# Weight reloads of the mixer split into per-chunk DMAs spread over the iteration's slots, with the last output-projection weights loaded early into the query columns

A Trainium2 kernel in raw Bass, reviewed for correctness before it was run.

## The reference

~~~python
import numpy as np
import jax
import jax.numpy as jnp
def _softmax(x, axis=-1):
    return jax.nn.softmax(x, axis=axis)
def _gelu(x):
    return jax.nn.gelu(x, approximate=True)
def _silu(x):
    return jax.nn.silu(x)
def _sigmoid(x):
    return jax.nn.sigmoid(x)
def _layernorm(x, axis=-1, eps=1e-05):
    m = jnp.mean(x, axis=axis, keepdims=True)
    v = jnp.var(x, axis=axis, keepdims=True)
    return (x - m) / jnp.sqrt(v + eps)
def _scatter_add(tgt, idx, src, axis=0):
    return tgt.at[idx].add(src)
def _segment_sum(src, seg, n):
    return jax.ops.segment_sum(src, seg, n)
kernel_name = 'mk_xattn_ffn_d1_seqx_r4_145707'
def setup_inputs(seed: int=0):
    np.random.seed(seed)
    _w = jnp.asarray
    def _rec_inputs():
        import jax
        import jax.numpy as jnp
        _rk = jax.random.key(seed)
        x = -7.109e-05 + 0.9999 * jax.random.normal(jax.random.fold_in(_rk, 1), (4, 512, 512), jnp.float32)
        _lenS = 512 - jax.random.randint(jax.random.fold_in(_rk, 7), (4,), 0, max(1, 512 // 4) + 1, jnp.int32)
        _lenS2 = 512 - jax.random.randint(jax.random.fold_in(_rk, 8), (4,), 0, max(1, 512 // 4) + 1, jnp.int32)
        _ctx_2048P = jax.random.normal(jax.random.fold_in(_rk, 11), (4, 16, 512), jnp.float32)
        _ctx_2048c = jax.random.dirichlet(jax.random.fold_in(_rk, 511), 0.3 * jnp.ones((16,), jnp.float32), (4, 512))
        _ctx_2048t = jnp.einsum('bsk,bkd->bsd', _ctx_2048c, _ctx_2048P)
        _ctx_2048t = _ctx_2048t * jax.lax.rsqrt(jnp.mean(jnp.square(_ctx_2048t)) + 1e-12) * 0.953939
        ctx_2048 = -3.05549e-07 + 0.0199987 * (_ctx_2048t + 0.3 * jax.random.normal(jax.random.fold_in(_rk, 611), (4, 512, 512), jnp.float32))
        return (x, ctx_2048)
    x, ctx_2048 = _rec_inputs()
    def _L0_xattn_setup():
        import jax, jax.numpy as jnp
        import numpy as np
        FP8_MAX = 448.0
        ACT_EPS = 0.0001
        W_EPS = 1e-06
        BLK = 128
        def quant_dequant_act_1x128(x):
            E, M, K = x.shape
            xb = x.reshape(E, M, K // BLK, BLK)
            amax = jnp.max(jnp.abs(xb), axis=-1, keepdims=True)
            safe = jnp.maximum(amax, ACT_EPS)
            q = (xb * (FP8_MAX / safe)).astype(jnp.float8_e4m3fn)
            return (q.astype(jnp.float32) * (safe / FP8_MAX)).reshape(E, M, K)
        def quant_dequant_weight_128x128(w):
            E, N, K = w.shape
            wb = w.reshape(E, N // BLK, BLK, K // BLK, BLK)
            amax = jnp.max(jnp.abs(wb), axis=(2, 4), keepdims=True)
            safe = jnp.maximum(amax, W_EPS)
            q = (wb * (FP8_MAX / safe)).astype(jnp.float8_e4m3fn)
            return (q.astype(jnp.float32) * (safe / FP8_MAX)).reshape(E, N, K)
        key = jax.random.key(seed)
        kx, kw = jax.random.split(key)
        E, M, K, N = (8, 1024, 512, 512)
        x = jax.random.normal(kx, (E, M, K), dtype=jnp.float32)
        weight = jax.random.normal(kw, (E, N, K), dtype=jnp.float32) * 0.02
        return {'x': x, 'weight': weight}
    _L0_xattn_all = _L0_xattn_setup()
    _L0_xattn_in = {k: v for k, v in _L0_xattn_all.items() if k in ()}
    del _L0_xattn_all
    def _L0_ffn_setup():
        import jax, jax.numpy as jnp
        import numpy as np
        ROPE_THETA = 1000000.0
        TOP_K = 2
        def rmsnorm(x, w, eps=1e-06):
            xf = x.astype(jnp.float32)
            n = jax.lax.rsqrt(jnp.mean(xf * xf, axis=-1, keepdims=True) + eps)
            return (xf * n).astype(x.dtype) * w
        def rope_tables(seq_len, head_dim):
            freqs = 1.0 / ROPE_THETA ** (jnp.arange(0, head_dim, 2, dtype=jnp.float32) / head_dim)
            t = jnp.arange(seq_len, dtype=jnp.float32)
            f = jnp.outer(t, freqs)
            return (jnp.cos(f), jnp.sin(f))
        def apply_rope(x, cos, sin):
            half = x.shape[-1] // 2
            x1, x2 = (x[..., :half], x[..., half:])
            c = cos[None, None]
            s = sin[None, None]
            return jnp.concatenate([x1 * c - x2 * s, x2 * c + x1 * s], axis=-1)
        key = jax.random.key(seed)
        ks = jax.random.split(key, 8)
        B, S, D = (2, 512, 512)
        Hq, Hkv, hd = (16, 4, 128)
        E, I = (8, 352)
        sc = 0.02
        return {'hidden': jax.random.normal(ks[0], (B, S, D), jnp.float32), 'attn_norm_w': jnp.ones((D,), jnp.float32), 'q_w': jax.random.normal(ks[1], (Hq * hd, D), jnp.float32) * sc, 'k_w': jax.random.normal(ks[2], (Hkv * hd, D), jnp.float32) * sc, 'v_w': jax.random.normal(ks[3], (Hkv * hd, D), jnp.float32) * sc, 'o_w': jax.random.normal(ks[4], (D, Hq * hd), jnp.float32) * sc, 'q_norm_w': jnp.ones((hd,), jnp.float32), 'k_norm_w': jnp.ones((hd,), jnp.float32), 'ffn_norm_w': jnp.ones((D,), jnp.float32), 'gate_w': jax.random.normal(ks[5], (E, D), jnp.float32) * sc, 'wg': jax.random.normal(ks[6], (E, I, D), jnp.float32) * sc, 'wu': jax.random.normal(ks[7], (E, I, D), jnp.float32) * sc, 'wd': jax.random.normal(jax.random.fold_in(key, 99), (E, D, I), jnp.float32) * sc}
    _L0_ffn_all = _L0_ffn_setup()
    _L0_ffn_in = {k: v for k, v in _L0_ffn_all.items() if k in ('attn_norm_w', 'q_w', 'k_w', 'v_w', 'o_w', 'q_norm_w', 'k_norm_w', 'ffn_norm_w', 'gate_w', 'wg', 'wu', 'wd')}
    del _L0_ffn_all
    return {'x': x, 'ctx_2048': ctx_2048, 'L0_ffn_attn_norm_w': _L0_ffn_in['attn_norm_w'], 'L0_ffn_q_w': _L0_ffn_in['q_w'], 'L0_ffn_k_w': _L0_ffn_in['k_w'], 'L0_ffn_v_w': _L0_ffn_in['v_w'], 'L0_ffn_o_w': _L0_ffn_in['o_w'], 'L0_ffn_q_norm_w': _L0_ffn_in['q_norm_w'], 'L0_ffn_k_norm_w': _L0_ffn_in['k_norm_w'], 'L0_ffn_ffn_norm_w': _L0_ffn_in['ffn_norm_w'], 'L0_ffn_gate_w': _L0_ffn_in['gate_w'], 'L0_ffn_wg': _L0_ffn_in['wg'], 'L0_ffn_wu': _L0_ffn_in['wu'], 'L0_ffn_wd': _L0_ffn_in['wd']}
def reference(x, ctx_2048, L0_ffn_attn_norm_w, L0_ffn_q_w, L0_ffn_k_w, L0_ffn_v_w, L0_ffn_o_w, L0_ffn_q_norm_w, L0_ffn_k_norm_w, L0_ffn_ffn_norm_w, L0_ffn_gate_w, L0_ffn_wg, L0_ffn_wu, L0_ffn_wd):
    import jax
    import jax.numpy as jnp
    def _L0_xattn_ref(x, weight):
        import jax, jax.numpy as jnp
        import numpy as np
        FP8_MAX = 448.0
        ACT_EPS = 0.0001
        W_EPS = 1e-06
        BLK = 128
        def quant_dequant_act_1x128(x):
            E, M, K = x.shape
            xb = x.reshape(E, M, K // BLK, BLK)
            amax = jnp.max(jnp.abs(xb), axis=-1, keepdims=True)
            safe = jnp.maximum(amax, ACT_EPS)
            q = (xb * (FP8_MAX / safe)).astype(jnp.float8_e4m3fn)
            return (q.astype(jnp.float32) * (safe / FP8_MAX)).reshape(E, M, K)
        def quant_dequant_weight_128x128(w):
            E, N, K = w.shape
            wb = w.reshape(E, N // BLK, BLK, K // BLK, BLK)
            amax = jnp.max(jnp.abs(wb), axis=(2, 4), keepdims=True)
            safe = jnp.maximum(amax, W_EPS)
            q = (wb * (FP8_MAX / safe)).astype(jnp.float8_e4m3fn)
            return (q.astype(jnp.float32) * (safe / FP8_MAX)).reshape(E, N, K)
        xq = quant_dequant_act_1x128(x)
        wq = quant_dequant_weight_128x128(weight)
        return jnp.einsum('emk,enk->emn', xq, wq)
    def _L0_ffn_ref(hidden, attn_norm_w, q_w, k_w, v_w, o_w, q_norm_w, k_norm_w, ffn_norm_w, gate_w, wg, wu, wd):
        import jax, jax.numpy as jnp
        import numpy as np
        ROPE_THETA = 1000000.0
        TOP_K = 2
        def rmsnorm(x, w, eps=1e-06):
            xf = x.astype(jnp.float32)
            n = jax.lax.rsqrt(jnp.mean(xf * xf, axis=-1, keepdims=True) + eps)
            return (xf * n).astype(x.dtype) * w
        def rope_tables(seq_len, head_dim):
            freqs = 1.0 / ROPE_THETA ** (jnp.arange(0, head_dim, 2, dtype=jnp.float32) / head_dim)
            t = jnp.arange(seq_len, dtype=jnp.float32)
            f = jnp.outer(t, freqs)
            return (jnp.cos(f), jnp.sin(f))
        def apply_rope(x, cos, sin):
            half = x.shape[-1] // 2
            x1, x2 = (x[..., :half], x[..., half:])
            c = cos[None, None]
            s = sin[None, None]
            return jnp.concatenate([x1 * c - x2 * s, x2 * c + x1 * s], axis=-1)
        B, S, D = hidden.shape
        hd = q_norm_w.shape[0]
        Hq = q_w.shape[0] // hd
        Hkv = k_w.shape[0] // hd
        n_rep = Hq // Hkv
        h = rmsnorm(hidden, attn_norm_w)
        q = (h @ q_w.T).reshape(B, S, Hq, hd)
        k = (h @ k_w.T).reshape(B, S, Hkv, hd)
        v = (h @ v_w.T).reshape(B, S, Hkv, hd)
        q = rmsnorm(q, q_norm_w).transpose(0, 2, 1, 3)
        k = rmsnorm(k, k_norm_w).transpose(0, 2, 1, 3)
        v = v.transpose(0, 2, 1, 3)
        cos, sin = rope_tables(S, hd)
        q = apply_rope(q, cos, sin)
        k = apply_rope(k, cos, sin)
        k = jnp.repeat(k, n_rep, axis=1)
        v = jnp.repeat(v, n_rep, axis=1)
        scale = 1.0 / jnp.sqrt(jnp.float32(hd))
        scores = jnp.einsum('bhqd,bhkd->bhqk', q, k) * scale
        causal = jnp.tril(jnp.ones((S, S), bool))
        scores = jnp.where(causal[None, None], scores, jnp.finfo(scores.dtype).min)
        attn = jnp.einsum('bhqk,bhkd->bhqd', jax.nn.softmax(scores, axis=-1), v)
        attn = attn.transpose(0, 2, 1, 3).reshape(B, S, Hq * hd)
        hidden = hidden + attn @ o_w.T
        h2 = rmsnorm(hidden, ffn_norm_w)
        T = B * S
        E = gate_w.shape[0]
        tok = h2.reshape(T, D)
        probs = jax.nn.softmax(tok @ gate_w.T, axis=-1)
        topv, topi = jax.lax.top_k(probs, TOP_K)
        topw = topv / (jnp.sum(topv, axis=-1, keepdims=True) + 1e-09)
        combine = jnp.zeros((T, E), tok.dtype).at[jnp.arange(T)[:, None], topi].set(topw)
        eg = jnp.einsum('td,eid->eti', tok, wg)
        eu = jnp.einsum('td,eid->eti', tok, wu)
        eo = jnp.einsum('eti,edi->etd', jax.nn.silu(eg) * eu, wd)
        moe_out = jnp.einsum('te,etd->td', combine, eo).reshape(B, S, D)
        return hidden + moe_out
    x = x + _L0_xattn_ref(_layernorm(x, axis=-1), ctx_2048)
    x = x + _L0_ffn_ref(_layernorm(x, axis=-1), L0_ffn_attn_norm_w, L0_ffn_q_w, L0_ffn_k_w, L0_ffn_v_w, L0_ffn_o_w, L0_ffn_q_norm_w, L0_ffn_k_norm_w, L0_ffn_ffn_norm_w, L0_ffn_gate_w, L0_ffn_wg, L0_ffn_wu, L0_ffn_wd)
    return x
_drawn_inputs = setup_inputs
def setup_inputs(seed=0):
    import zlib
    import numpy as np
    out = dict(_drawn_inputs(seed))
    spreads = {'L0_ffn_attn_norm_w': (1.0, 0.6),
     'L0_ffn_q_norm_w': (1.0, 0.6),
     'L0_ffn_k_norm_w': (1.0, 0.6),
     'L0_ffn_ffn_norm_w': (1.0, 0.6)}
    factors = {'L0_ffn_gate_w': 4.244, 'L0_ffn_wg': 3.793, 'L0_ffn_wu': 3.727, 'L0_ffn_wd': 3.713}
    for name, (base, spread) in spreads.items():
        noise = np.random.default_rng([zlib.crc32(name.encode()), seed]).standard_normal(out[name].shape)
        drawn = base * np.exp(spread * noise) if base else spread * noise
        out[name] = jnp.asarray(drawn.astype(out[name].dtype))
    for name, factor in factors.items():
        out[name] = (out[name] * factor).astype(out[name].dtype)
    return out
~~~

## The kernel before

This version passed the check below.

Parts that the change does not touch are left out, as marked.

~~~python
import concourse.bass as bass
from concourse import mybir
from contextlib import ExitStack
F32 = mybir.dt.float32
F32R = mybir.dt.float32r
BF16 = mybir.dt.bfloat16
U32 = mybir.dt.uint32
I32 = mybir.dt.int32
ALU = mybir.AluOpType
ACT = mybir.ActivationFunctionType
AX = mybir.AxisListType
B, S, D = 4, 512, 512
P = 128
NT = B * S // P
TT = S // P
KC = D // P
HD = 128
HQ, HKV = 16, 4
G = HQ // HKV
E, I = 8, 352
IC = -(-I // P)
IP = IC * P
CH = 512
FP8_MAX = 448.0
RSQRT_MAGIC = float(0x5F3759DF)
EXPONENT_BITS = 0x7F800000
FP8_LEAST_NORMAL = 2.0 ** -6
FP8_ROUND = 1.5 * 2.0 ** 20
SPLITS = ((0, 0), (0, 1), (1, 0))
ROW = D + 3
# ... lines 31 to 49 left out
def build(nc, x, ctxT, w_attn, wqkvo, qn, kn, cos, sin, w_ffn, gate, wexp, ident_d, mask_d, dispf_d, disph_d, out):
    with ExitStack() as ctx:
        ident = ctx.enter_context(nc.sbuf_tensor("ident", [P, P], F32))
        logits = ctx.enter_context(nc.sbuf_tensor("logits", [P, NT, E], F32))
        wx_dram = nc.dram_tensor("wx_scratch", (E, 2, P, ECOLS), F32, kind="Internal").ap()
        row_dram = nc.dram_tensor("row_scratch", (B * S, ROW), F32, kind="Internal").ap()
        wcolf, extra = ctx.enter_context(nc.sbuf_tensor("wcolf", [P, KC], F32)), ctx.enter_context(nc.sbuf_tensor("extra", [P, NT, 3], F32))
        last_acc = ctx.enter_context(nc.sbuf_tensor("last_acc", [P, TT, D], F32))
        x2_saved, hid_added = ctx.enter_context(nc.semaphore("x2_saved")), ctx.enter_context(nc.semaphore("hid_added"))
        f_in, shifted, exped, weighed, extra_saved = (ctx.enter_context(nc.semaphore(n)) for n in ("dispf_in", "shifted", "exped", "weighed", "extra_saved"))
        mixer(nc, x, ctxT, w_attn, wqkvo, wexp, wx_dram, qn, kn, cos, sin, w_ffn, gate, ident_d, mask_d, dispf_d, ident, logits, wcolf, extra, last_acc, x2_saved, hid_added, f_in, shifted, exped, weighed, extra_saved,
              row_dram, out)
        we = ctx.enter_context(nc.sbuf_tensor("we", [P, RING_WE * 2 * ECOLS], F32R))
        ecum = ctx.enter_context(nc.sbuf_tensor("ecum", [P, E], I32))
        gu_in, dn_in = ([ctx.enter_context(nc.semaphore(f"{n}{i}")) for i in range(RING_WE)] for n in ("gu_in", "dn_in"))
# ... lines 65 to 71 left out
        idg, ids, eoff, eneed = (ctx.enter_context(nc.sbuf_tensor(n, [P, NTP], I32)) for n in ("idg", "ids", "eoff", "eneed"))
        first, second = (ctx.enter_context(nc.sbuf_tensor(n, [P, NTP], F32)) for n in ("first", "second"))
        xg = [ctx.enter_context(nc.sbuf_tensor(f"xg{i}", [P, ROW], F32)) for i in range(NG)]
        x_in = [ctx.enter_context(nc.semaphore(f"xg_in{i}")) for i in range(NG)]
        moe(nc, dispf_d, disph_d, load_expert, we, gu_in, dn_in, ident, logits, idg, ids, first, second, eoff, eneed, ecum, extra, xg, x_in, last_acc,
            x2_saved, hid_added, f_in, shifted, exped, weighed, extra_saved, row_dram, out)
FILL = {(0, 1): (('u', 4),),
        (0, 2): (('q', 0),),
        (0, 3): (('kv', 0), ('q', 1)),
        (1, 1): (('kv', 1),),
        (1, 2): (('q', 2),),
        (1, 3): (('kv', 2),),
        (2, 1): (('q', 3),),
        (2, 2): (('kv', 3),),
        (2, 3): (('o', 0), ('n', 0), ('o', 1)),
        (3, 1): (('m', 0), ('o', 2)),
        (3, 2): (('o', 3),),
        (3, 3): (('t', 0), ('t', 1), ('t', 2), ('t', 3))}
FRONT = ({(0, 1): (('cm', 0), ('cs', 0)),
# ... lines 91 to 117 left out
         {})
FRONT_FIRST = ({}, {}, {(3, 3): [("ht", 3)]}, {})
ROUTE = {(0, 1): (('rs', 0), ('rs', 1)),
         (1, 1): (('rs', 2),),
         (1, 2): (('rs', 3), ('rn', 0), ('rt', 0)),
         (1, 3): (('rl', 0),),
         (2, 2): (('rt', 1),),
         (2, 3): (('rl', 1), ('rt', 2)),
         (3, 1): (('rl', 2),),
         (3, 2): (('rt', 3),)}
ROUTE_FIRST = {(3, 3): [("rl", 3)]}
SPLIT_Q = {(2, 1): (('wq', 0), ('wq', 1), ('wq', 2)),
           (3, 1): (('wq', 3), ('wq', 4), ('wq', 5))}
SPLIT_O = {(0, 1): (('wo', 0),),
           (1, 1): (('wo', 1), ('wo', 2), ('wo', 3))}
SPLIT_E = [(0, 2), (0, 3), (1, 1), (1, 2), (1, 3), (2, 1), (2, 2), (2, 3), (3, 1), (3, 2)]
FIRST_E = 5
GU = 2 * I
ECOLS = KC * GU + IC * D
PIECES = [(k * GU + u * I, I, k) for k in range(KC) for u in range(2)] + [(KC * GU + n * IP, IP, None) for n in range(IC * D // IP)]
NPIECE = E * len(PIECES)
RING_E = 2
NIT = B * HKV
NORM_STEPS = 4
NEWTON_STEPS = 11
RING_X = 3
RING_W = 3
RAW = ([("q", j, c) for j in range(3) for c in range(6)] + [("o", 0, c) for c in range(G)] + [("q", 3, c) for c in range(6)]
       + [("o", j, c) for j in range(1, HKV) for c in range(G)])
NRAW = len(RAW)
RING_A = 6
LAG = 2
def need(engine, sem, count):
    if count > 0:
        engine.wait_ge(sem, count)
def units(it, h, place):
    b, g = divmod(it, HKV)
    slot = (h, place)
    if b + 1 < B:
        yield from FRONT_FIRST[g].get(slot, ())
    if g == HKV - 1 and b:
        yield from ROUTE_FIRST.get(slot, ())
    for kind, i in FILL.get(slot, ()):
        if (kind != "o" or it) and (it + 1 < NIT or kind in "ou"):
            yield kind, i
    if b + 1 < B:
        yield from FRONT[g].get(slot, ())
    if g == HKV - 1 and b:
        yield from ROUTE.get(slot, ())
    if it + 2 < HKV:
        yield from SPLIT_Q.get(slot, ())
    if 1 <= it <= HKV:
        yield from SPLIT_O.get(slot, ())
    if it >= FIRST_E and slot in SPLIT_E:
        m = (it - FIRST_E) * len(SPLIT_E) + SPLIT_E.index(slot)
        if m < NPIECE:
            yield "ew", m
def mixer(nc, x, ctxT, w_attn, wqkvo, wexp, wx_dram, qn, kn, cos, sin, w_ffn, gate_d, ident_d, mask_d, dispf_d, ident, logits, wcolf, extra, last_acc,
          x2_saved, hid_added, f_in, shifted, exped, weighed, extra_saved, row_dram, out):
    with ExitStack() as ctx:
        def sb(name, shape, dt=F32):
            return ctx.enter_context(nc.sbuf_tensor(name, shape, dt))
        def sem(name):
            return ctx.enter_context(nc.semaphore(name))
        NCH, QKV = 10, 6
        R = G * HD + HD
        H = HD // 2
        KEYS = [(q + 1) * P for q in range(TT)]
        P_AT = [sum(KEYS[:q]) for q in range(TT)]
        QS = [S - j * P for j in range(TT)]
        PT_AT = [sum(QS[:j]) for j in range(TT)]
        ws_dram = nc.dram_tensor("ws_scratch", (HKV, 2, P, NCH * CH), F32, kind="Internal").ap()
# ... lines 190 to 211 left out
        NB = KC * TT
# ... lines 213 to 231 left out
        bank = [ctx.enter_context(nc.psum_tensor(f"bank{i}", [P, S], F32)) for i in range(8)]
        AUX, SC, PT, PV = 2, 3, 5, 7
        TR = (PT, PT + 1, AUX, PT, AUX)
        FIRST_T, FIRST_P = (PT, PT + 1, AUX, PV), (0, 1, SC, SC + 1)
        const_in, table_in, table_step = sem("const_in"), sem("table_in"), sem("table_step")
        stage_in = [sem(f"stage_in{i}") for i in range(RING_W)]
        wq_in, wkv_in, wo_in = ([sem(f"{n}{i}") for i in range(2)] for n in ("wq_in", "wkv_in", "wo_in"))
        q_saved, kv_saved, o_saved = ([sem(f"{n}{i}") for i in range(2)] for n in ("q_saved", "kv_saved", "o_saved"))
        ehi_saved, elo_saved = [sem(f"ehi_saved{i}") for i in range(RING_E)], [sem(f"elo_saved{i}") for i in range(RING_W)]
        exp_hi, exp_lo = sem("exp_hi"), sem("exp_lo")
        wqkv_hi, wqkv_lo, wo_hi, wo_lo = sem("wqkv_hi"), sem("wqkv_lo"), sem("wo_hi"), sem("wo_lo")
        projq, projkv = sem("projq"), sem("projkv")
        q_squared, kv_squared = sem("q_squared"), sem("kv_squared")
        q_rotated, kv_rotated, rope_added, k_ready = sem("q_rotated"), sem("kv_rotated"), sem("rope_added"), sem("k_ready")
# ... lines 246 to 264 left out
        NF = NT - TT
        part = [cb[:, n, 0:NF * E].rearrange("p (t e) -> p t e", e=E) for n in range(KC)]
        pcol = [cb[:, n, 2 * NF * E:2 * NF * E + NF] for n in range(KC)]
        block = ctx.enter_context(nc.Block())
        def wqkv(j, i):
            return aT[i] if j == 0 else w[i]
        def wq(j, i, k):
            return wqkv(j, i)[:, k, :]
        def wkv(j, i, k):
            return wqkv(j, i)[:, KC + k // 2, (k % 2) * 2 * HD:(k % 2 + 1) * 2 * HD]
        def q_bank(j, t):
            return bank[0] if j else bank[(0, SC)[t % 2]]
        def kv_bank(j, t):
            return bank[1] if j else bank[(1, SC + 1)[t % 2]]
        def tr_bank(f, t):
            return bank[AUX] if f else bank[FIRST_T[t]]
        def wo(i, h):
            return w[i][:, QKV + h, :]
        def pieces(c):
            if c < KC:
                return ((slice(0, CH), wcol[:, c:c + 1]),)
            return tuple((slice(i * 2 * HD, (i + 1) * 2 * HD), wcol[:, 2 * (c - KC) + i:2 * (c - KC) + i + 1]) for i in range(2))
        @block.sync
        def _(sp):
            def load_x(f):
                if f >= RING_X:
                    sp.wait_ge(hid_added, 16 * (f - RING_X + 1))
                    sp.wait_ge(x2_saved, 16 * (f - RING_X + 1))
                    sp.wait_ge(squared, TT * (f - RING_X + 1))
                    sp.wait_ge(rt_done, TT * (f - RING_X + 1))
                for t in range(TT):
                    sp.dma_start(acc[f % RING_X][:, t, :], x[f * S + t * P:f * S + (t + 1) * P, :]).then_inc(x_in[t], 16)
            def load_ctx(f):
# ... lines 298 to 301 left out
            def load_raw(n):
                kind, j, c = RAW[n]
                if n >= RING_W:
                    old, oj, oc = RAW[n - RING_W]
                    if old == "q":
                        sp.wait_ge(wqkv_lo, QKV * oj + oc + 1)
                    else:
                        sp.wait_ge(wo_lo, G * oj + oc + 1)
                sp.dma_start(stage[n % RING_W], wqkvo[j, c if kind == "q" else QKV + c, :, :]).then_inc(stage_in[n % RING_W], 16)
            def load_exp(m):
                n = NRAW + m
                if m < RING_W:
                    sp.wait_ge(wo_lo, NIT - RING_W + m + 1)
                else:
                    sp.wait_ge(elo_saved[n % RING_W], 16 * ((m - RING_W) // RING_W + 1))
                e, (at, cols, _) = m // len(PIECES), PIECES[m % len(PIECES)]
                sp.dma_start(stage[n % RING_W][:, 0:cols], wexp[e, :, at:at + cols]).then_inc(stage_in[n % RING_W], 16)
            def save_exp(m):
                e, (at, cols, _) = m // len(PIECES), PIECES[m % len(PIECES)]
                sp.wait_ge(exp_hi, m + 1)
                sp.dma_start(wx_dram[e, 0, :, at:at + cols], ehi[m % RING_E][:, 0:cols].bitcast(F32)).then_inc(ehi_saved[m % RING_E], 16)
                sp.wait_ge(exp_lo, m + 1)
                sp.dma_start(wx_dram[e, 1, :, at:at + cols], stage[(NRAW + m) % RING_W][:, 0:cols]).then_inc(elo_saved[(NRAW + m) % RING_W], 16)
            def save_split(g, lo, hi, saved):
                for i in range(2):
                    sp.dma_start(ws_dram[g, i, :, lo * CH:hi * CH], (wqkv(g, i) if hi <= QKV else w[i])[:, lo:hi, :].rearrange("p c n -> p (c n)").bitcast(F32)).then_inc(saved[i], 16)
            def load_split(g, lo, hi, saved, landed):
                for i in range(2):
                    sp.wait_ge(saved[i], 16 * HKV if lo >= QKV else 16 * (HKV - 1))
                    if g == 0 and hi <= QKV:
                        sp.wait_ge(first_saved[i], 32)
                    sp.dma_start(w[i][:, lo:hi, :].rearrange("p c n -> p (c n)").bitcast(F32), ws_dram[g, i, :, lo * CH:hi * CH]).then_inc(landed[i], 16)
            def load_q(j):
                sp.wait_ge(projq, TT * j)
                load_split(j % HKV, 0, KC, q_saved, wq_in)
            def load_kv(j):
                sp.wait_ge(projkv, TT * j)
                load_split(j % HKV, KC, QKV, kv_saved, wkv_in)
            def load_o(j):
                sp.wait_ge(o_done, TT * j)
                load_split(j % HKV, QKV, NCH, o_saved, wo_in)
            def save_qkv(j):
                sp.wait_ge(wqkv_lo, QKV * (j + 1))
                save_split(j, 0, KC, q_saved if j else first_saved)
                save_split(j, KC, QKV, kv_saved if j else first_saved)
            def save_o(j):
                sp.wait_ge(wo_lo, G * (j + 1))
                save_split(j, QKV, NCH, o_saved)
            def save_x1(f):
                for t in range(TT):
                    sp.wait_ge(x1_ready, TT * f + t + 1)
                    sp.dma_start(out[f * S + t * P:f * S + (t + 1) * P, :], acc[f % RING_X][:, t, :]).then_inc(x1_saved, 16)
            def save_x2(rb):
                sp.wait_ge(o_added, TT * HKV * (rb + 1))
                sp.dma_start(row_dram[rb * S:(rb + 1) * S, 0:D].rearrange("(t p) d -> p t d", p=P), acc[rb % RING_X][:, :, :]).then_inc(x2_saved, 16)
            load_x(0)
# ... lines 358 to 360 left out
            for dst, src in ((mask_sb[:, :], mask_d), (wcolf[:, :], w_ffn), (gate[:, :, :], gate_d)):
                sp.dma_start(dst, src).then_inc(table_in, 16)
            for n in range(RING_W, QKV):
                load_raw(n)
            save_x1(0)
            for n in range(QKV, 2 * QKV):
                load_raw(n)
            load_x(1)
            load_ctx(1)
            save_qkv(0)
            for it in range(NIT):
                b, g = divmod(it, HKV)
                if it + 1 < HKV:
                    save_qkv(it + 1)
                if g == 0 and 1 <= b and b + 1 < B:
                    load_x(b + 1)
                if it == 0:
                    for n in range(12, 18):
                        load_raw(n)
                if it == 1:
                    for n in range(18, 25):
                        load_raw(n)
                    save_o(0)
                    for n in range(25, 28):
                        load_raw(n)
                if 2 <= it <= HKV:
                    for n in range(28 + G * (it - 2), 28 + G * (it - 1)):
                        load_raw(n)
                if g == HKV - 1 and b:
                    save_x2(b - 1)
                for h in range(G):
                    for place in range(1, 4):
                        for kind, m in units(it, h, place):
                            if kind == "ew":
                                save_exp(m)
                                if m + RING_W < NPIECE:
                                    load_exp(m + RING_W)
                        if (h, place) == (0, 3) and g == 2 and b + 1 < B:
                            save_x1(b + 1)
                            if b + 2 < B:
                                load_ctx(b + 2)
                        if (h, place) == (2, 1) and 2 <= it <= HKV:
                            save_o(it - 1)
                        if (h, place) == (2, 1) and HKV <= it + 2 < NIT:
                            load_q(it + 2)
                        if (h, place) == (2, 2) and HKV <= it + 2 < NIT:
                            load_kv(it + 2)
                if it >= HKV:
                    load_o(it)
                if it == NIT - 2:
                    sp.wait_ge(xp_done, NT)
                    sp.dma_start(cb[:, 3, 0:NF * E], dispf_d[:, E * NT:E * NT + NF * E]).then_inc(f_in, 16)
                if it == FIRST_E - 1:
                    for m in range(RING_W):
                        load_exp(m)
            sp.wait_ge(weighed, 2)
            sp.dma_start(row_dram[0:NF * P, RMS:ROW].rearrange("(t p) d -> p t d", p=P), extra[:, 0:NF, :]).then_inc(extra_saved, 16)
            save_x2(B - 1)
            sp.wait_ge(extra_saved, 16)
            sp.wait_ge(x1_saved, 16 * TT * B)
            for i in range(RING_E):
                sp.wait_ge(ehi_saved[i], 16 * ((NPIECE - i + RING_E - 1) // RING_E))
            for i in range(RING_W):
                sp.wait_ge(elo_saved[i], 16 * ((NPIECE - (i - NRAW) % RING_W + RING_W - 1) // RING_W))
        @block.gpsimd
        def _(pool):
# ... lines 427 to 433 left out
            def add_rope(j, t):
                if j == 0:
                    pool.wait_ge(kv_rotated, t + 1)
                    nc.gpsimd.tensor_tensor(r[:, t, G * HD:R], r[:, t, G * HD:R], rot[t % 2][:, G * HD:R], ALU.add).then_inc(rope_added, 1)
                    return
                pool.wait_ge(kv_rotated, TT * j + t + 1)
                nc.gpsimd.tensor_tensor(r[:, t, :], r[:, t, :], rot[t % 2][:, :], ALU.add).then_inc(rope_added, 1)
# ... lines 441 to 499 left out
        def _(pe):
# ... lines 501 to 517 left out
            def first_maxima():
                pe.wait_ge(camax_done, KC)
                nc.tensor.transpose(bank[PV][0:NB, 0:P], camax[:, :], ident[:, :]).then_inc(cm_turned, 1)
                pe.wait_ge(cm_spread, 1)
                nc.tensor.transpose(bank[PV][:, P:P + NB], cmb[:, :], ident[0:NB, 0:NB]).then_inc(cm_back, 1)
            def first_products():
                for k in range(KC):
                    pe.wait_ge(cd_ready, k + 1)
                    for t in range(TT):
                        if k == 0:
                            pe.wait_ge(xT_ready, t + 1)
                        last = nc.tensor.matmul(bank[FIRST_P[t]][:, :], r[:, t, k * P:(k + 1) * P], cb[:, k, :], start=(k == 0), stop=(k == KC - 1))
                        if k == KC - 1:
                            last.then_inc(xp_done, 1)
            def transposes_h(f, t):
                n = TT * f + t
                pe.wait_ge(acc_ready, n + 1)
                pe.wait_ge(x1_ready, TT * (f + 1))
                if f and t:
                    pe.wait_ge(hlo_ready, n)
                for k in range(KC):
                    last = nc.tensor.transpose(tr_bank(f, t)[:, k * P:(k + 1) * P], acc[f % RING_X][:, t, k * P:(k + 1) * P], ident[:, :])
                last.then_inc(ht_done, 1)
            def transposes_r(rb, t):
                n = TT * rb + t
                pe.wait_ge(o_added, TT * HKV * (rb + 1))
                if t == 0:
                    pe.wait_ge(qk_lo, (G + 1) * min(HKV * (rb + 2), NIT))
                need(pe, lg_ready, n)
                for k in range(KC):
                    last = nc.tensor.transpose(bank[AUX][:, k * P:(k + 1) * P], acc[rb % RING_X][:, t, k * P:(k + 1) * P], ident[:, :])
                last.then_inc(rt_done, 1)
            def last_transposes(t):
                n = NT - TT + t
                pe.wait_ge(o_added, TT * (NIT - 1) + t + 1)
                if t == 0:
                    pe.wait_ge(lg_ready, NT - TT)
                for k in range(KC):
                    last = nc.tensor.transpose(bank[AUX + t][:, k * P:(k + 1) * P], acc[(B - 1) % RING_X][:, t, k * P:(k + 1) * P], ident[:, :])
                last.then_inc(rt_done, 1)
            def last_route(t):
                pe.wait_ge(tok_ready, NT - TT + t + 1)
                if t == 0:
                    pe.wait_ge(at_lo, G * NIT)
                for k in range(KC):
                    last = nc.tensor.matmul(bank[PV][:, t * E:(t + 1) * E], r[:, t, k * P:(k + 1) * P], gate[:, k, :], start=(k == 0), stop=(k == KC - 1))
                last.then_inc(rl_done, 1)
            def route(rb, t):
                pe.wait_ge(tok_ready, TT * rb + t + 1)
                pe.wait_ge(gate_ready, 1)
                for k in range(KC):
                    last = nc.tensor.matmul(bank[AUX][:, 0:E], xT[:, k, :], gate[:, k, :], start=(k == 0), stop=(k == KC - 1))
                last.then_inc(rl_done, 1)
            def project(j, t, kv):
                b = j // HKV
                if j == 0:
                    pe.wait_ge(hlo_ready, t + 1)
                elif t == 0 and not kv:
                    pe.wait_ge(hlo_ready, TT * (b + 1))
                if t == 0 and j < HKV:
                    pe.wait_ge(wqkv_lo, QKV * j + (QKV if kv else KC))
                elif t == 0:
                    for i in range(2):
                        pe.wait_ge(wkv_in[i] if kv else wq_in[i], 16 * (j - HKV + 1))
                need(pe, kv_rotated if kv else q_rotated, TT * j + t if j else t - 1)
                if t == 0:
                    need(pe, o_added, TT * (j - 2))
                if j == 0 and not kv:
                    pe.wait_ge(x1_ready, TT)
                o = kv_bank(j, t)[:, 0:2 * HD] if kv else q_bank(j, t)[:, :]
                for k in range(KC):
                    for n, (a, c) in enumerate(SPLITS):
                        last = nc.tensor.matmul(o, hT[a][:, k, t * P:(t + 1) * P], wkv(j, c, k) if kv else wq(j, c, k),
                                                start=(k == 0 and n == 0), stop=(k == KC - 1 and n == 2))
                last.then_inc(projkv if kv else projq, 1)
            def transpose_qk(j, i):
                it = j - 1
                if i == 1 and j == 0:
                    pe.wait_ge(first_added, TT)
                if i == 0:
                    pe.wait_ge(k_ready, j + 1)
                    need(pe, pt_copied, 16 * it + 4 * (G - LAG))
                if i == 2 and j:
                    b, g = divmod(it, HKV)
                    if g == 1 and b + 1 < B:
                        pe.wait_ge(x1_ready, TT * (b + 1) + 3)
                    if g == 2 and b + 1 < B:
                        pe.wait_ge(hlo_ready, TT * (b + 2))
                    if g == HKV - 1 and b:
                        pe.wait_ge(lg_ready, TT * b)
                if i >= 2:
                    need(pe, qk_lo, (G + 1) * j + {2: 0, 3: 1, 4: 3}[i])
                at = G * HD if i == 0 else (i - 1) * HD
                for t in range(TT):
                    last = nc.tensor.transpose(bank[TR[i]][:, t * P:(t + 1) * P], r[:, t, at:at + HD], ident[:, :])
                last.then_inc(qk_tr, 1)
            def score(it, h, q):
# ... lines 615 to 618 left out
                for n, (a, c) in enumerate(SPLITS):
                    nc.tensor.matmul(o[:, 0:KEYS[q]], qT[a][:, h, q * P:(q + 1) * P], kT[it % 2][c][:, 0:KEYS[q]], start=(n == 0), stop=False)
                nc.tensor.matmul(o[:, q * P:(q + 1) * P], identb[:, :], mask[:, :], start=False, stop=True).then_inc(scored, 1)
            def transpose_p(s, j):
                if j == 0:
# ... lines 624 to 626 left out
                for q in range(j, TT):
                    last = nc.tensor.transpose(bank[PT + j % 2][:, (q - j) * P:(q - j + 1) * P],
                                               prob[s % (LAG + 1)][:, P_AT[q] + j * P:P_AT[q] + (j + 1) * P], ident[:, :])
                last.then_inc(pt_tr, 1)
            def values(s, j):
                it, h = divmod(s, G)
                if h == 0 and j == 0:
                    pe.wait_ge(kv_rotated, TT * (it + 1))
                if j == 0:
                    need(pe, at_lo, s)
                pe.wait_ge(pt_copied, 4 * s + j + 1)
                nc.tensor.matmul(bank[PV][:, j * P:S], v[it % (LAG + 1)][:, j, :], pT[:, PT_AT[j]:PT_AT[j] + QS[j]],
                                 start=(j == 0), stop=(j == TT - 1)).then_inc(pv_step, 1)
            def output(o, t):
                if t == 0:
                    if o < HKV:
                        pe.wait_ge(wo_lo, G * (o + 1))
                    else:
                        for i in range(2):
                            pe.wait_ge(wo_in[i], 16 * (o - HKV + 1))
                    pe.wait_ge(at_lo, G * (o + 1))
                    pe.wait_ge(q_rotated, TT * min(o + 3, NIT))
                if t == 1:
                    pe.wait_ge(kv_rotated, TT * min(o + 3, NIT))
                need(pe, o_added, TT * o + t - 1)
                for h in range(G):
                    for n, (a, c) in enumerate(SPLITS):
                        last = nc.tensor.matmul(bank[t % 2][:, :], aT[a][:, (G * o + h) % RING_A, t * P:(t + 1) * P], wo(c, h),
                                                start=(h == 0 and n == 0), stop=(h == G - 1 and n == 2))
                last.then_inc(o_done, 1)
            pe.wait_ge(const_in, 16 * 6)
            first_maxima()
            for t in range(TT):
                transposes_x(0, t)
            first_products()
            for t in range(TT):
                transposes_h(0, t)
            for t in range(TT):
                project(0, t, False)
            for t in range(TT):
                project(0, t, True)
            for i in range(G):
                transpose_qk(0, i)
            for it in range(NIT):
                b, g = divmod(it, HKV)
                work = {"q": lambda t: project(it + 1, t, False), "kv": lambda t: project(it + 1, t, True), "o": lambda t: output(it - 1, t),
                        "t": lambda i: transpose_qk(it + 1, i), "u": lambda i: transpose_qk(it, i),
                        "xt": lambda t: transposes_x(b + 1, t), "xp": lambda t: product_x(b + 1, t), "ht": lambda t: transposes_h(b + 1, t),
                        "rt": lambda t: transposes_r(b - 1, t), "rl": lambda t: route(b - 1, t)}
                def fill(h, place):
                    for kind, i in units(it, h, place):
                        if kind in work:
                            work[kind](i)
                for h in range(G):
# ... lines 681 to 700 left out
                    fill(h, 3)
            for s in range(G * NIT - LAG, G * NIT):
                for j in range(TT):
                    transpose_p(s, j)
                    if j:
                        values(s, j - 1)
                values(s, TT - 1)
            output(NIT - 1, 0)
            output(NIT - 1, 1)
            last_transposes(0)
# ... lines 711 to 720 left out
        def _(act):
# ... lines 722 to 770 left out
            def hi_qkv(j, c):
                n = RAW.index(("q", j, c))
                act.wait_ge(stage_in[n % RING_W], 16 * (n // RING_W + 1))
                if j >= 2:
                    act.wait_ge(projq if c < KC else projkv, TT * j)
                    act.wait_ge(q_saved[0] if c < KC else kv_saved[0], 16 * (j - 1))
                for sl, scale_w in pieces(c):
                    last = nc.scalar.activation(wqkv(j, 0)[:, c, sl], stage[n % RING_W][:, sl], ACT.Copy, scale=scale_w)
                last.then_inc(wqkv_hi, 1)
            def hi_o(j, c):
# ... lines 781 to 783 left out
                need(act, o_saved[0], 16 * j)
                nc.scalar.activation(w[0][:, QKV + c, :], stage[n % RING_W], ACT.Copy).then_inc(wo_hi, 1)
            def hi_exp(m):
                n, (_, cols, k) = NRAW + m, PIECES[m % len(PIECES)]
# ... lines 788 to 804 left out
            def last_copy(t):
                act.wait_ge(rt_done, NT - TT + t + 1)
                act.wait_ge(qk_tr, (G + 1) * NIT)
                nc.scalar.activation(r[:, t, 0:D], bank[AUX + t][:, :], ACT.Copy).then_inc(tok_ready, 1)
            def copy_tok(rb, t):
# ... lines 810 to 813 left out
            def square_q(j, t):
                act.wait_ge(projq, TT * j + t + 1)
                if j:
                    act.wait_ge(rope_added, TT * j + t - 1)
# ... lines 818 to 841 left out
            def hi_attn(s):
# ... lines 843 to 845 left out
                if s >= RING_A:
                    act.wait_ge(o_done, TT * ((s - RING_A) // G + 1))
                nc.scalar.activation(aT[0][:, s % RING_A, :], bank[PV][:, :], ACT.Copy).then_inc(at_hi, 1)
            def hi_qk(j, i):
                act.wait_ge(qk_tr, (G + 1) * j + i + 1)
# ... lines 851 to 891 left out
            for it in range(NIT):
                b, g = divmod(it, HKV)
                work = {"q": lambda t: square_q(it + 1, t), "kv": lambda t: square_kv(it + 1, t),
# ... lines 895 to 899 left out
                        "wq": lambda c: hi_qkv(it + 2, c), "wo": lambda c: hi_o(it - 1, c), "ew": hi_exp}
                def fill(h, place):
                    for kind, i in units(it, h, place):
                        if kind in work:
# ... lines 904 to 937 left out
        def _(dve):
# ... lines 939 to 1038 left out
            def lo_qkv(j, c):
                n = RAW.index(("q", j, c))
                dve.wait_ge(wqkv_hi, QKV * j + c + 1)
                if j >= 2:
                    dve.wait_ge(q_saved[1] if c < KC else kv_saved[1], 16 * (j - 1))
                for sl, scale_w in pieces(c):
                    last = nc.vector.scalar_tensor_tensor(wqkv(j, 1)[:, c, sl], stage[n % RING_W][:, sl], scale_w, wqkv(j, 0)[:, c, sl].bitcast(F32),
# ... lines 1046 to 1053 left out
            def lo_exp(m):
# ... lines 1055 to 1057 left out
                if k is None:
                    nc.vector.tensor_tensor(o, i, hi, ALU.subtract).then_inc(exp_lo, 1)
                else:
                    nc.vector.scalar_tensor_tensor(o, i, wcolf[:, k:k + 1], hi, ALU.mult, ALU.subtract).then_inc(exp_lo, 1)
            def route_norm(rb):
                dve.wait_ge(squared, TT * (rb + 1))
# ... lines 1064 to 1067 left out
            def keep_logits(rb, t):
                n = TT * rb + t
                dve.wait_ge(rl_done, n + 1)
                nc.vector.tensor_scalar(logits[:, n, :], bank[AUX][:, 0:E], extra[:, n, 0:1], None, ALU.mult).then_inc(lg_ready, 1)
            def rotate(j, t, kv):
                n, at, heads, name = (kv_bank(j, t)[:, 0:HD], G * HD, 1, "k") if kv else (q_bank(j, t)[:, :], 0, G, "q")
                src = n.rearrange("p (h d) -> p h d", h=heads)
# ... lines 1075 to 1091 left out
                last = nc.vector.tensor_tensor(o2[:, :, H:HD], src[:, :, 0:H], s[:, H:HD].unsqueeze(1).broadcast_to([P, heads, H]), ALU.mult)
                last.then_inc(kv_rotated if kv else q_rotated, 1)
            def rest_kv(j, t):
                rotate(j, t, True)
# ... lines 1096 to 1130 left out
            def lo_attn(s):
                dve.wait_ge(at_hi, s + 1)
                if s == 0:
                    dve.wait_ge(first_saved[1], 32)
                nc.vector.tensor_tensor(aT[1][:, s % RING_A, :], bank[PV][:, :], aT[0][:, s % RING_A, :].bitcast(F32), ALU.subtract).then_inc(at_lo, 1)
            def lo_qk(j, i):
                dve.wait_ge(qk_hi, (G + 1) * j + i + 1)
                hi, lo = (kT[j % 2][0][:, :], kT[j % 2][1][:, :]) if i == 0 else (qT[0][:, i - 1, :], qT[1][:, i - 1, :])
                nc.vector.tensor_tensor(lo, bank[TR[i]][:, :], hi.bitcast(F32), ALU.subtract).then_inc(qk_lo, 1)
            def add_output(o, t):
                dve.wait_ge(o_done, TT * o + t + 1)
# ... lines 1142 to 1186 left out
            for it in range(NIT):
                b, g = divmod(it, HKV)
                work = {"q": lambda t: rotate(it + 1, t, False), "kv": lambda t: rest_kv(it + 1, t), "o": lambda t: add_output(it - 1, t),
# ... lines 1190 to 1196 left out
                        "wq": lambda c: lo_qkv(it + 2, c), "wo": lambda c: lo_o(it - 1, c), "ew": lo_exp}
                def fill(h, place):
                    for kind, i in units(it, h, place):
                        if kind in work:
# ... lines 1201 to 1254 left out
NTILE = B * S * 2 // P + E - 1
NTP = 40
RING_WE = 4
ROUND23 = 1.5 * 2.0 ** 23
NG = 6
AHEAD = 3
DISPF_COLS = 2 * E * NT + 1 + 4 * NTP
DISPH_COLS = 2 * P + 2 * NT + NTP * 2 * NT
def moe(nc, dispf_d, disph_d, load_expert, we, gu_in, dn_in, ident, logits, idg, ids, first, second, eoff, eneed, ecum, extra, xg, x_in, last_acc,
        x2_saved, hid_added, f_in, shifted, exped, weighed, extra_saved, row_dram, out):
    with ExitStack() as ctx:
        def sb(name, shape, dt=F32):
            return ctx.enter_context(nc.sbuf_tensor(name, shape, dt))
        def sem(name):
            return ctx.enter_context(nc.semaphore(name))
# ... lines 1270 to 1275 left out
        xtr = ctx.enter_context(nc.psum_tensor("xtr", [P, D], F32))
        gu = [[ctx.enter_context(nc.psum_tensor(f"gu{i}_{u}", [P, D], F32)) for u in range(2)] for i in range(2)]
        htr = ctx.enter_context(nc.psum_tensor("htr", [P, D], F32))
        dn = [ctx.enter_context(nc.psum_tensor(f"dn{i}", [P, D], F32)) for i in range(2)]
# ... lines 1280 to 1285 left out
        JT = 2 * NT
# ... lines 1287 to 1318 left out
        def _(sp):
            def landed(e, down):
                sp.wait_ge((dn_in if down else gu_in)[e % RING_WE], 32 * (e // RING_WE + 1))
                sp.sem_inc(dn_ready if down else gu_ready, 1)
# ... lines 1323 to 1385 left out
        def _(pe):
# ... lines 1387 to 1427 left out
            nc.tensor.matmul(pos, trib, chT[:, :], start=True, stop=False)
            nc.tensor.matmul(pos, onesb[:, :], excl[:, :], start=False, stop=True).then_inc(placed, 1)
            for n in range(JT):
                pe.wait_ge(onehots, 1 if n < NT else 2)
# ... lines 1432 to 1486 left out
        def _(dve):
            own = Steps(dve, own_sem)
            row = [P, NT, E]
            V = nc.vector
# ... lines 1491 to 1602 left out
def kernel(x, ctx_2048, L0_ffn_attn_norm_w, L0_ffn_q_w, L0_ffn_k_w, L0_ffn_v_w, L0_ffn_o_w, L0_ffn_q_norm_w, L0_ffn_k_norm_w,
# ... lines 1604 to 1628 left out
    dispf = np.concatenate([
        every * reset.reshape(1, -1), every * np.tile(E - np.arange(E, dtype=f), NT)[None, :], p[:, None], B * S + P * (np.arange(NTP, dtype=f) % 3)[None, :] + p[:, None],
# ... lines 1631 to 1646 left out
    args = [nc.dram_tensor(n, a.shape, mybir.dt.from_np(a.dtype), kind="ExternalInput").ap() for n, a in arrays.items()]
    out = nc.dram_tensor("out", (B * S + 3 * P, D), F32, kind="ExternalOutput").ap()
# ... lines 1649 to 1652 left out
~~~

## The change

The split query, key/value and output weights are reloaded from DRAM one chunk at a time, at fixed slots of each iteration, instead of in large transfers issued together. `LOAD_Q`, `LOAD_KV`, `LOAD_O` and `LOAD_LAST` name the slots, and the waits on the landing semaphores are scaled by the number of chunks. After the last query projection the query columns of `w` are free. The output weights of the last iteration therefore go there ahead of time, and `wo(o, i, h)` reads them from there, so the final projection need not wait for its weights.

~~~diff
--- before.py
+++ after.py
@@ -129,8 +129,12 @@
 SPLIT_Q = {(2, 1): (('wq', 0), ('wq', 1), ('wq', 2)),
            (3, 1): (('wq', 3), ('wq', 4), ('wq', 5))}
 SPLIT_O = {(0, 1): (('wo', 0),),
            (1, 1): (('wo', 1), ('wo', 2), ('wo', 3))}
+LOAD_Q = ((2, 2), (2, 3), (3, 1), (3, 2))
+LOAD_KV = ((3, 1), (3, 3))
+LOAD_O = ((0, 1), (0, 2), (0, 3), (1, 1))
+LOAD_LAST = ((1, 2), (1, 3), (2, 1), (2, 2))
 SPLIT_E = [(0, 2), (0, 3), (1, 1), (1, 2), (1, 3), (2, 1), (2, 2), (2, 3), (3, 1), (3, 2)]
 FIRST_E = 5
 GU = 2 * I
 ECOLS = KC * GU + IC * D
@@ -277,10 +281,10 @@
         def kv_bank(j, t):
             return bank[1] if j else bank[(1, SC + 1)[t % 2]]
         def tr_bank(f, t):
             return bank[AUX] if f else bank[FIRST_T[t]]
-        def wo(i, h):
-            return w[i][:, QKV + h, :]
+        def wo(o, i, h):
+            return w[i][:, h if o == NIT - 1 else QKV + h, :]
         def pieces(c):
             if c < KC:
                 return ((slice(0, CH), wcol[:, c:c + 1]),)
             return tuple((slice(i * 2 * HD, (i + 1) * 2 * HD), wcol[:, 2 * (c - KC) + i:2 * (c - KC) + i + 1]) for i in range(2))
@@ -324,23 +328,26 @@
                 sp.dma_start(wx_dram[e, 1, :, at:at + cols], stage[(NRAW + m) % RING_W][:, 0:cols]).then_inc(elo_saved[(NRAW + m) % RING_W], 16)
             def save_split(g, lo, hi, saved):
                 for i in range(2):
                     sp.dma_start(ws_dram[g, i, :, lo * CH:hi * CH], (wqkv(g, i) if hi <= QKV else w[i])[:, lo:hi, :].rearrange("p c n -> p (c n)").bitcast(F32)).then_inc(saved[i], 16)
-            def load_split(g, lo, hi, saved, landed):
+            def load_chunk(g, c, saved, landed, to=None):
                 for i in range(2):
-                    sp.wait_ge(saved[i], 16 * HKV if lo >= QKV else 16 * (HKV - 1))
-                    if g == 0 and hi <= QKV:
+                    sp.wait_ge(saved[i], 16 * HKV if c >= QKV else 16 * (HKV - 1))
+                    if g == 0 and c < QKV:
                         sp.wait_ge(first_saved[i], 32)
-                    sp.dma_start(w[i][:, lo:hi, :].rearrange("p c n -> p (c n)").bitcast(F32), ws_dram[g, i, :, lo * CH:hi * CH]).then_inc(landed[i], 16)
-            def load_q(j):
+                    sp.dma_start(w[i][:, c if to is None else to, :].bitcast(F32), ws_dram[g, i, :, c * CH:(c + 1) * CH]).then_inc(landed[i], 16)
+            def load_q(j, c):
                 sp.wait_ge(projq, TT * j)
-                load_split(j % HKV, 0, KC, q_saved, wq_in)
-            def load_kv(j):
+                load_chunk(j % HKV, c, q_saved, wq_in)
+            def load_kv(j, c):
                 sp.wait_ge(projkv, TT * j)
-                load_split(j % HKV, KC, QKV, kv_saved, wkv_in)
-            def load_o(j):
+                load_chunk(j % HKV, KC + c, kv_saved, wkv_in)
+            def load_o(j, c):
                 sp.wait_ge(o_done, TT * j)
-                load_split(j % HKV, QKV, NCH, o_saved, wo_in)
+                load_chunk(j % HKV, QKV + c, o_saved, wo_in)
+            def load_last_o(c):
+                sp.wait_ge(projq, TT * NIT)
+                load_chunk(HKV - 1, QKV + c, o_saved, wo_in, c)
             def save_qkv(j):
                 sp.wait_ge(wqkv_lo, QKV * (j + 1))
                 save_split(j, 0, KC, q_saved if j else first_saved)
                 save_split(j, KC, QKV, kv_saved if j else first_saved)
@@ -389,8 +396,18 @@
                 if g == HKV - 1 and b:
                     save_x2(b - 1)
                 for h in range(G):
                     for place in range(1, 4):
+                        slot = (h, place)
+                        if HKV <= it + 2 < NIT:
+                            if slot in LOAD_Q:
+                                load_q(it + 2, LOAD_Q.index(slot))
+                            if slot in LOAD_KV:
+                                load_kv(it + 2, LOAD_KV.index(slot))
+                        if HKV < it and slot in LOAD_O:
+                            load_o(it - 1, LOAD_O.index(slot))
+                        if it == NIT - 1 and slot in LOAD_LAST:
+                            load_last_o(LOAD_LAST.index(slot))
                         for kind, m in units(it, h, place):
                             if kind == "ew":
                                 save_exp(m)
                                 if m + RING_W < NPIECE:
@@ -400,14 +417,8 @@
                             if b + 2 < B:
                                 load_ctx(b + 2)
                         if (h, place) == (2, 1) and 2 <= it <= HKV:
                             save_o(it - 1)
-                        if (h, place) == (2, 1) and HKV <= it + 2 < NIT:
-                            load_q(it + 2)
-                        if (h, place) == (2, 2) and HKV <= it + 2 < NIT:
-                            load_kv(it + 2)
-                if it >= HKV:
-                    load_o(it)
                 if it == NIT - 2:
                     sp.wait_ge(xp_done, NT)
                     sp.dma_start(cb[:, 3, 0:NF * E], dispf_d[:, E * NT:E * NT + NF * E]).then_inc(f_in, 16)
                 if it == FIRST_E - 1:
@@ -577,9 +588,9 @@
                 if t == 0 and j < HKV:
                     pe.wait_ge(wqkv_lo, QKV * j + (QKV if kv else KC))
                 elif t == 0:
                     for i in range(2):
-                        pe.wait_ge(wkv_in[i] if kv else wq_in[i], 16 * (j - HKV + 1))
+                        pe.wait_ge(wkv_in[i] if kv else wq_in[i], 16 * (2 if kv else KC) * (j - HKV + 1))
                 need(pe, kv_rotated if kv else q_rotated, TT * j + t if j else t - 1)
                 if t == 0:
                     need(pe, o_added, TT * (j - 2))
                 if j == 0 and not kv:
@@ -642,17 +653,17 @@
                     if o < HKV:
                         pe.wait_ge(wo_lo, G * (o + 1))
                     else:
                         for i in range(2):
-                            pe.wait_ge(wo_in[i], 16 * (o - HKV + 1))
+                            pe.wait_ge(wo_in[i], 16 * G * (o - HKV + 1))
                     pe.wait_ge(at_lo, G * (o + 1))
                     pe.wait_ge(q_rotated, TT * min(o + 3, NIT))
                 if t == 1:
                     pe.wait_ge(kv_rotated, TT * min(o + 3, NIT))
                 need(pe, o_added, TT * o + t - 1)
                 for h in range(G):
                     for n, (a, c) in enumerate(SPLITS):
-                        last = nc.tensor.matmul(bank[t % 2][:, :], aT[a][:, (G * o + h) % RING_A, t * P:(t + 1) * P], wo(c, h),
+                        last = nc.tensor.matmul(bank[t % 2][:, :], aT[a][:, (G * o + h) % RING_A, t * P:(t + 1) * P], wo(o, c, h),
                                                 start=(h == 0 and n == 0), stop=(h == G - 1 and n == 2))
                 last.then_inc(o_done, 1)
             pe.wait_ge(const_in, 16 * 6)
             first_maxima()
~~~

## The check

The check is the build for the chip, then a run in the instruction-level simulator with its race detector on. The run must end, and the outputs must be finite and agree with the reference within bounds. The ways it can end:

A. it passes
B. a data race: two accesses to the same memory (SBUF, PSUM or DRAM) that nothing orders, a PSUM bank conflict among them
C. a semaphore race: a wait that different increments can meet, or an increment or clear that is not ordered with a wait and can change what the wait sees
D. deadlock or hang: instructions wait on each other for ever, whether the build finds the cycle, the simulator stops, or the run times out
E. NaN or inf turns up in an output or on the way
F. wrong values: finite, but they differ from the reference by more than the check allows
G. a read of memory that was never written or still holds another tile's data, or an access out of bounds
H. the build refuses the kernel: no space, an operand or instruction that the hardware rules do not allow, or a check of the builder such as low-precision accumulation
I. the chip stops the program with an error

## The review, before the run

**Query reloads.** `load_q(it + 2, c)` runs at (2,2), (2,3), (3,1) and (3,2), behind `sp.wait_ge(projq, TT * j)`. The last `project(it+1, 3, False)` is at (2,1), so the wait can be met and PE has finished with the columns. Four chunks give 64 per j on each `wq_in[i]`, matching `16 * KC * (j - HKV + 1)`. The next j's loads wait on `projq` from matmuls issued after PE passed the earlier `wq_in` wait. No later increment can therefore stand in for an earlier one. Safe.

**Key/value reloads.** Two chunks go to columns 4 and 5 at (3,1) and (3,3), behind `projkv`. They give 32 per j, and the wait uses `16 * 2`. The same chain orders successive j. Safe.

**Ordinary output reloads.** `load_o(it - 1, c)` covers j = 4..14 at it = 5..15, behind `o_done >= TT * j`, so `output(j-1)` has finished reading columns 6..9. The reader `output(it-1)` starts at (2,3), after the slots (0,1) to (1,1). Between two ordinary j the `o_done` wait keeps the next set of increments behind the previous wait. Safe up to j = 14 considered alone.

**Last output reload, data.** `load_last_o` writes `w[i][:, 0:4]` after `projq >= 64`, that is, after `project(15, 3, False)`. `load_q(15)` was issued at it = 13 and consumed. `wo` reads column h only for o = 15. No overlap with columns 6..9, and no write races with a read there.

**Last output reload, semaphore.** This is the place that deserves the least trust. `load_last_o` increments the same `wo_in[i]` as `load_o(14, c)`. Its only other gates, `projq >= 64` and the long-finished `o_saved`, say nothing about `wo_in`.

- Through j = 13, `wo_in[i]` totals 10 × 64 = 640.
- At it = 15, SP issues `load_o(14, 0..3)` at (0,1), (0,2), (0,3) and (1,1), which brings it to 704.
- SP then issues `load_last_o(0..3)` at (1,2), (1,3), (2,1) and (2,2), up to 768.
- `output(14, 0)`, at slot (2,3) on PE, waits for `16 * G * (14 - 4 + 1)` = 704.

SP does not stall between the two groups. `projq` reached 64 during it = 14. The 96 expert pieces end at it = 14, so no `save_exp` wait falls in it = 15. All eight transfers per `w[i]` can thus be in flight on one semaphore before PE executes its wait.

The value 704 can be made from, say, three landed chunks of j = 14 plus early engine completions of the fourth and of last-iteration chunks, while part of column 9 is still unwritten. The Trainium skill's page "DMA: Bandwidth & Descriptors" states that completion is not FIFO per issuing engine and asks for one semaphore per in-flight slot. Issue order on SP therefore does not close the gap.

The old code had no such overlap: `load_o(15)` waited for `o_done >= 60`, after `output(14)` had passed its wait. Elsewhere the kernel keeps separate semaphores for some of the transfers that overlap (`x_in[t]`, `stage_in[i]`, `elo_saved[i]`).

The final wait, `16 * G * 12` = 768, is the full total and is unambiguous. In simulated time the j = 14 chunks probably land long before (2,3), so values would likely be right. The race detector should still object to the wait at 704.

**Deadlock.** SP at (2,2) waits on PE work of (2,1). Expert pieces are loaded three ahead, so ACT and DVE can reach that point. The `o_done` wait at (0,1) concerns the previous iteration. No cycle found.

**Shapes and DRAM.** Each transfer is [128, 512], with the f32r tile viewed as F32 as before. `ws_dram` offsets `c * CH` match the saved layout. The `saved` and `first_saved` conditions carry over with `c >= QKV` and `c < QKV`. Numerics are unchanged.

Chances: A 13%, B 9%, C 71%, D 3%, E 0.5%, F 2%, G 0.5%, H 0.5%, I 0.5%.

Forecast: C

## The result

The version failed with a semaphore race.

~~~text
SemaphoreRace: PE (I-8647) waits for semaphore $117 wo_in0 >= 704, which can be met by SP (I-1417) (incremented it to 656), SP (I-1422) (incremented it to 672), SP (I-1427) (incremented it to 688), SP (I-1432) (incremented it to 704) and also by SP (I-1437) (incremented it to 720), SP (I-1442) (incremented it to 736), SP (I-1447) (incremented it to 752), SP (I-1452) (incremented it to 768): on hardware the wait may pass after either.
~~~

## The repair

A later version passed the same check. Against the failing version:

~~~diff
--- before.py
+++ after.py
@@ -340,19 +340,19 @@
                 load_chunk(j % HKV, c, q_saved, wq_in)
             def load_kv(j, c):
                 sp.wait_ge(projkv, TT * j)
                 load_chunk(j % HKV, KC + c, kv_saved, wkv_in)
             def load_o(j, c):
                 sp.wait_ge(o_done, TT * j)
                 load_chunk(j % HKV, QKV + c, o_saved, wo_in)
             def load_last_o(c):
                 sp.wait_ge(projq, TT * NIT)
-                load_chunk(HKV - 1, QKV + c, o_saved, wo_in, c)
+                load_chunk(HKV - 1, QKV + c, o_saved, wq_in, c)
             def save_qkv(j):
                 sp.wait_ge(wqkv_lo, QKV * (j + 1))
                 save_split(j, 0, KC, q_saved if j else first_saved)
                 save_split(j, KC, QKV, kv_saved if j else first_saved)
             def save_o(j):
                 sp.wait_ge(wo_lo, G * (j + 1))
                 save_split(j, QKV, NCH, o_saved)
             def save_x1(f):
                 for t in range(TT):
@@ -648,19 +648,22 @@
                 pe.wait_ge(pt_copied, 4 * s + j + 1)
                 nc.tensor.matmul(bank[PV][:, j * P:S], v[it % (LAG + 1)][:, j, :], pT[:, PT_AT[j]:PT_AT[j] + QS[j]],
                                  start=(j == 0), stop=(j == TT - 1)).then_inc(pv_step, 1)
             def output(o, t):
                 if t == 0:
                     if o < HKV:
                         pe.wait_ge(wo_lo, G * (o + 1))
                     else:
                         for i in range(2):
-                            pe.wait_ge(wo_in[i], 16 * G * (o - HKV + 1))
+                            if o == NIT - 1:
+                                pe.wait_ge(wq_in[i], 16 * KC * (NIT - HKV + 1))
+                            else:
+                                pe.wait_ge(wo_in[i], 16 * G * (o - HKV + 1))
                     pe.wait_ge(at_lo, G * (o + 1))
                     pe.wait_ge(q_rotated, TT * min(o + 3, NIT))
                 if t == 1:
                     pe.wait_ge(kv_rotated, TT * min(o + 3, NIT))
                 need(pe, o_added, TT * o + t - 1)
                 for h in range(G):
                     for n, (a, c) in enumerate(SPLITS):
                         last = nc.tensor.matmul(bank[t % 2][:, :], aT[a][:, (G * o + h) % RING_A, t * P:(t + 1) * P], wo(o, c, h),
                                                 start=(h == 0 and n == 0), stop=(h == G - 1 and n == 2))
~~~

## Which parts matter

Each of these was run through the same check:

- only the part of the repair at lines 349 to 349 (from `load_chunk(HKV - 1, QKV + c, o_saved, wo_in, c)`) of the failing version: deadlocked ("DeadlockException: Deadlock detected! / simulate(): machine quiescent with 17 timeline(s) still parked — deadlock: /   core 0 I-12163: parked on SemWait { wait: SyncWait { sync_type: semaphore, id: 162, ant_name: Some("o_added"), wait_mode: sem_ge_imm, wait_value: Some(61), wait_reg: None }, receive_overhead_ns: 4 }")
- only the part of the repair at lines 657 to 657 (from `pe.wait_ge(wo_in[i], 16 * G * (o - HKV + 1))`) of the failing version: failed with a semaphore race, as before

## Why

**The fault.** Two groups of DMAs raise the same semaphore, and nothing holds the second group back until the wait on the first has passed. `load_o` and `load_last_o` both pass `wo_in` to `load_chunk`, which adds 16 per chunk to each `wo_in[i]`.

**The counts.** Ordinary reloads run for j = 4 to 15 − 1 = 14, four chunks each.
- After j = 13, ten reloads have given 10 × 64 = 640.
- The four chunks of j = 14 take `wo_in[i]` to 656, 672, 688 and 704.
- The four chunks of `load_last_o` take it to 720, 736, 752 and 768.

These are the eight values the tool prints for `wo_in0`. PE waits in `output(14, 0)` for `16 * G * (o - HKV + 1)` = 16 × 4 × 11 = 704.

**Why nothing orders them.** In the last trip, SP issues `load_o(14, c)` at the slots of `LOAD_O`, then `load_last_o(c)` at those of `LOAD_LAST`. All of these precede (2,3), where PE calls `output(14, 0)`.

`load_last_o` waits for `projq` >= 64, which `project(15, 3, False)` supplies one trip earlier. It also waits for `o_saved`, which finished long before. Neither wait depends on PE having passed 704. The last-weight chunks can therefore fill the count in place of a j = 14 chunk that has not landed.

In the old kernel `load_o(15)` waited for `o_done` >= 60, which comes after `output(14)`. The early load dropped that order and kept the semaphore.

**The repair.** It has two halves, and the part runs show that neither passes alone.
- Line 349 moves the last loads to `wq_in`. That leaves 704 as the total of `wo_in[i]`, so only the intended increments can meet the wait.
- The branch at line 657 makes `output(15, 0)` wait for `wq_in[i]` >= 16 × 4 × 13 = 832. That is 768 from the twelve query reloads plus 64 from the last loads.

`wq_in` does not inherit the race. The previous wait on it, 768, stands in `project(15, 0, False)`. On PE that precedes `project(15, 3, False)`, whose increment brings `projq` to 64. SP waits for that 64 before it issues any last load. So 768 has been passed before the next increment begins, and 832 is the full total. This is a cure: the order is real, and no check was bypassed.

**The halves alone.** With only line 349, `output(15, 0)` still waits for `wo_in[i]` >= 768, but the total is now 704. On PE that wait stands before the matmuls that would raise `o_done` to 61. `add_output(15, 0)` waits for that value through `dve.wait_ge(o_done, TT * o + t + 1)`, so `o_added` stays at 60. The printed line, parked on `o_added` for 61, is a consequence of this.

With only line 657, the two groups still share `wo_in`, and the same kind of race is reported. By the counts, `wq_in` would then stop at 768 and 832 would never come; no run shows that second failure.

**What the repair leaves alone.** The slot tables, the split of the query, key/value and ordinary output reloads, the scaled waits and `wo(o, i, h)` all remain in the passing version.

**Not settled.** The printed line of the deadlock does not name the engine of its parked instruction. No run shows whether the failing version would have produced wrong values.

## On a chip

It could do harm. The Trainium skill's page "DMA: Bandwidth & Descriptors" says that DMA completion is not FIFO per issuing engine, and that two DMAs in flight on one semaphore were seen to let a wait pass over stale data. Here `output(14)` could then multiply by a column that still holds the weights of j = 13, but the j = 14 chunks are issued several slots ahead of the wait, so how often this would happen is not shown.

## The review in hindsight

The review was right in both letter and cause, and its numbers agree with the values the tool prints: 640 before, 704 after `load_o(14, c)`, 768 after `load_last_o`, against a wait for 704.

The deciding step was to ask what `load_last_o` waits for, and to find that "`projq >= 64` and the long-finished `o_saved`, say nothing about `wo_in`". It then checked that SP does not stall between the two groups, by noting that `projq` had already reached 64 and counting the 96 expert pieces as finished one trip earlier. It also compared this with the old gate, `o_done >= 60`.

It separated the total wait at 768, which is unambiguous, from the intermediate wait at 704, which is not. The remark that the values "would likely be right" is marked as probable and remains untested.

## What to carry to other kernels

When a load is moved earlier, look again at every semaphore it raises: the wait that used to delay the load may also have kept its increments behind an earlier wait on that semaphore. For each wait below the final total, name what keeps a later increment from standing in for one that the wait counts. Moving a load to another semaphore must also move its waiter; here one half alone deadlocked and the other half alone still raced. For a semaphore shared by two groups of DMAs, check that, as with `wq_in` in the repair, the new increments are issued only after those that the previous wait counts are known to have landed.
